# A change to a kernel

A Trainium2 kernel in raw Bass. Each change is traced through the code before it is run; then its result is given, and at the end why.

## The inputs

The reference program's inputs, by name, type and shape:

~~~text
x: float32 [32, 112, 256]
ctx_768: float32 [32, 375, 192]
L0_xattn_Wq: float32 [256, 512]
L0_xattn_Wk: float32 [192, 512]
L0_xattn_Wv: float32 [192, 512]
L0_xattn_Wout: float32 [512, 256]
L0_xattn_bout: float32 [256]
L0_ffn_Wr: float32 [256, 8]
L0_ffn_rb: float32 [8]
L0_ffn_W1: float32 [8, 256, 512]
L0_ffn_W2: float32 [8, 512, 256]
L0_ffn_W3: float32 [8, 256, 512]
L0_ffn_Ws1: float32 [256, 512]
L0_ffn_Ws2: float32 [512, 256]
L0_ffn_Ws3: float32 [256, 512]
~~~

## The kernel

This version passes the check below. Parts that the changes do not touch are left out, as marked.

~~~python
from contextlib import ExitStack
import concourse.bass as bass
from concourse import mybir
F32 = mybir.dt.float32
F32R = mybir.dt.float32r
U32 = mybir.dt.uint32
ALU = mybir.AluOpType
ACT = mybir.ActivationFunctionType
AX = mybir.AxisListType
EPS = 1e-5
def wait(eng, sem, count):
# ... lines 12 to 29 stand in the diff
def first_unit(p, odd, last):
    if isinstance(p, int) and p == 0:
        units, split = len(PROLOGUE), len(PROLOGUE)
    else:
        before = len(PROLOGUE) - 1
        units, split = before + 24 * p, before + 1 + 22 * p
    if odd:
        names = names_of(p, False, last)
        units, split = units + len(names), split + sum(u != "wout" for u in names)
    return units, split
def unit_count(p, odd, last, name):
    return first_unit(p, odd, last)[0] + names_of(p, odd, last).index(name) + 1
def split_count(p, odd, last, name):
    names = names_of(p, odd, last)
    return first_unit(p, odd, last)[1] + sum(u != "wout" for u in names[: names.index(name)]) + 1
def bank_of(p, odd, last, name):
# ... lines 46 to 52 stand in the diff
    return unit_count(p - 1, True, False, name)
def build(nc, x, ctx, Wq, Wk, Wv, Wout, bout, Wr, rb, W1, W2, W3, Ws1, Ws2, Ws3, out):
    B, N, D = x.shape
    _, M, C = ctx.shape
    INNER = Wq.shape[1]
    HEADS, DH = 8, INNER // 8
    E, _, H = W1.shape
    TOKENS = B * N
    KR = 125
    KT = M // KR
    ME = M + 1
    CT = C - 128
    PAIRS = B // 2
    N2 = 2 * N
    assert KT * KR == M and CT == 64 and DH == 64 and D == 256 and B % 2 == 0
# ... lines 68 to 72 left out
    TC = CHUNK // 128
    MH = H // 128
# ... lines 75 to 78 left out
    x1_dram = nc.dram_tensor("x1_scratch", (TOKENS, D), F32, kind="Internal").ap()
    top = ExitStack()
    sb = lambda name, shape, dt=F32, at=top: at.enter_context(nc.sbuf_tensor(name, shape, dt))
    sem = lambda name: top.enter_context(nc.semaphore(name))
    with top:
        stage = sb("stage", [128, 4096])
        w_hi1 = sb("w_hi1", [128, PIECES * 512], F32R)
# ... lines 86 to 92 stand in the diff
        def load_expert(eng, w1, w3, w2, s):
            eng.dma_start(stage[:, 0:1024].rearrange("p (k n) -> p k n", k=2),
                          w1.rearrange("(k p) n -> p k n", p=128)).then_inc(s, 16)
            eng.dma_start(stage[:, 1024:2048].rearrange("p (k n) -> p k n", k=2),
                          w3.rearrange("(k p) n -> p k n", p=128)).then_inc(s, 16)
            eng.dma_start(stage[:, 2048:3072].rearrange("p (k n) -> p k n", k=4),
# ... lines 99 to 101 left out
def attention(nc, g):
    (x, ctx, Wq, Wk, Wv, Wout, bout, Ws1, Ws2, Ws3) = (g[k] for k in "x ctx Wq Wk Wv Wout bout Ws1 Ws2 Ws3".split())
    (N, D, M, ME, INNER, HEADS, DH, KR, KT, CT, PAIRS, N2, QSCALE) = (
        g[k] for k in "N D M ME INNER HEADS DH KR KT CT PAIRS N2 QSCALE".split())
    (stage, w_hi1, w_lo1, ident, bank, weights_in, bout_in, x1_stored, sw_hi, sw_lo, x1_dram, load_expert, PIECES) = (
        g[k] for k in "stage w_hi1 w_lo1 ident bank weights_in bout_in x1_stored sw_hi sw_lo x1_dram load_expert PIECES".split())
# ... lines 108 to 110 left out
    sem = lambda name: own.enter_context(nc.semaphore(name))
    with own:
        wq_hi, wq_lo = sb("wq_hi", [128, 2, INNER], F32R), sb("wq_lo", [128, 2, INNER], F32R)
        wk_hi, wk_lo = sb("wk_hi", [128, 2, INNER], F32R), sb("wk_lo", [128, 2, INNER], F32R)
        wv_hi, wv_lo = sb("wv_hi", [128, 2, INNER], F32R), sb("wv_lo", [128, 2, INNER], F32R)
# ... lines 116 to 122 left out
        minus_half, eps = sb("minus_half", [N, 2]), sb("eps", [N, 2])
        rstd = sb("rstd", [N, 2])
        xT_hi, xT_lo = sb("xT_hi", [128, 2, N2], F32R), sb("xT_lo", [128, 2, N2], F32R)
        ctx_in = [sb(f"ctx_in{i}", [KR, KT, 256]) for i in range(2)]
        cT_hi, cT_lo = sb("cT_hi", [128, ME], F32R), sb("cT_lo", [128, ME], F32R)
        cT_tail = sb("cT_tail", [128, ME], F32R)
        q_hi, q_lo = sb("q_hi", [128, HEADS, 2, N], F32R), sb("q_lo", [128, HEADS, 2, N], F32R)
        k_hi = [sb(f"k_hi{i}", [128, 4, ME], F32R) for i in range(2)]
        k_lo = [sb(f"k_lo{i}", [128, 4, ME], F32R) for i in range(2)]
        v_hi = [sb(f"v_hi{i}", [KR, KT, INNER], F32R) for i in range(2)]
        v_lo = [sb(f"v_lo{i}", [KR, KT, INNER], F32R) for i in range(2)]
        probs = sb("probs", [N, 4, M])
        neg_max, row_sum, inv_sum = sb("neg_max", [N, 16]), sb("row_sum", [N, 16]), sb("inv_sum", [N, 16])
        pT_hi = sb("pT_hi", [KR, 2, KT, 2, N], F32R)
        pT_lo = sb("pT_lo", [KR, 2, KT, 2, N], F32R)
        oT_hi = [sb(f"oT_hi{i}", [128, 4, N], F32R) for i in range(2)]
        oT_lo = [sb(f"oT_lo{i}", [128, 4, N], F32R) for i in range(2)]
        x_res = [sb(f"x_res{i}", [N, D]) for i in range(2)]
        x1 = [sb(f"x1_{i}", [N, D]) for i in range(2)]
        S_BANK, PT_BANK, O_BANK, U_BANK = bank[0:2], bank[2:4], bank[4], bank[5:8]
        x_loaded = sem("x_loaded")
# ... lines 144 to 149 stand in the diff
        unit_made, unit_hi, unit_done = sem("unit_made"), sem("unit_hi"), sem("unit_done")
        res_biased = sem("res_biased")
        scores_made, max_ready, exp_ready, inv_ready, probs_ready = (
# ... lines 153 to 159 stand in the diff
            return t[:, 2 * i:2 * i + 2, :] if kind == "o" else t[:, i, :]
        def staged(n, kind):
            s = stage[:, n * 512:(n + 1) * 512]
            return s.rearrange("p (k n) -> p k n", k=2) if kind == "o" else s
        def heads_of(name, half):
            first = 4 * int(name[1]) + half
            return slice(first, first + 3, 2)
        def ps_q(ps, rows):
            return ps[rows, 0:2 * N2].rearrange("p (m b n) -> p m b n", m=2, b=2)
# ... lines 169 to 179 left out
        block = own.enter_context(nc.Block())
        @block.sync
        def _(sp):
            def load_ctx(b, i):
# ... lines 184 to 203 stand in the diff
            sp.dma_start(x_res[1][:], x[1]).then_inc(res_loaded[1], 16)
            sp.wait_ge(xn_ready, 1)
            sp.dma_start(x_in[:], x_rows(2, 2)).then_inc(x_loaded, 16)
            sp.wait_ge(unit_made, PROLOGUE.index("c1") + 1)
            load_ctx(2, 0)
            sp.wait_ge(aw_hi, len(AW))
            sp.wait_ge(aw_lo, len(AW))
            load_expert(sp, Ws1, Ws3, Ws2, weights_in[1])
            def store(b, i, count):
                sp.wait_ge(unit_done, count)
                sp.dma_start(x1_dram[bass.ds(b * N, N), :], x1[i][:]).then_inc(x1_stored[i], 16)
            def body(p, last):
                first = isinstance(p, int) and p == 0
                two_more = not isinstance(p, int) or p + 2 < PAIRS
                if not last:
                    sp.wait_ge(unit_made, unit_count(p, False, last, "c1"))
                    load_ctx(2 * p + 3, 1)
                if not first:
                    store(2 * p - 1, 1, unit_count(p, False, last, "wout"))
                    sp.dma_start(x_res[1][:], batch_of(2 * p + 1)).then_inc(res_loaded[1], 16)
                if two_more:
                    sp.wait_ge(xn_ready, p + 2)
                    sp.dma_start(x_in[:], x_rows(2 * p + 4, 2)).then_inc(x_loaded, 16)
                    sp.wait_ge(unit_made, unit_count(p, True, last, "c1"))
                    load_ctx(2 * p + 4, 0)
                store(2 * p, 0, unit_count(p, True, last, "wout"))
# ... lines 230 to 236 left out
            sp.wait_ge(unit_done, unit_count(PAIRS - 1, True, True, "wout") + 1)
            sp.dma_start(x1_dram[(2 * PAIRS - 1) * N:2 * PAIRS * N, :], x1[1][:]).then_inc(x1_stored[1], 16)
            for i in range(2):
                sp.wait_ge(x1_stored[i], 16 * PAIRS)
            sp.wait_ge(sw_hi, PIECES)
            sp.wait_ge(sw_lo, PIECES)
            load_expert(sp, W1[0], W3[0], W2[0], weights_in[2])
        @block.gpsimd
        def _(pool):
            pool.memset(ident[:], 0.0).then_inc(ident_zero, 1)
            pool.memset(minus_half[:], -0.5).then_inc(consts_ready, 1)
# ... lines 248 to 254 stand in the diff
                pool.wait_ge(var_eps_ready, n)
                pool.tensor_tensor(rstd[:], var_eps[:], minus_half[:], ALU.pow).then_inc(rstd_ready, 1)
# ... lines 257 to 263 stand in the diff
            add_bout(1, 1)
            def body(p, last):
                for s in range(16):
                    pool.wait_ge(inv_ready, 16 * p + s + 1)
                    pool.tensor_tensor(probs[:, s % 4, :], probs[:, s % 4, :],
                                       inv_sum[:, s:s + 1].to_broadcast([N, M]), ALU.mult).then_inc(probs_ready, 1)
# ... lines 270 to 273 left out
                if isinstance(p, int) and p == 0:
                    pool.wait_ge(weights_in[1], 48)
                    for j in range(PIECES):
                        cols = slice(j * 512, (j + 1) * 512)
                        pool.wait_ge(sw_hi, j + 1)
                        pool.tensor_tensor(w_lo1[:, cols], stage[:, cols], w_hi1[:, cols].bitcast(F32),
                                           ALU.subtract).then_inc(sw_lo, 1)
# ... lines 281 to 288 stand in the diff
                act.wait_ge(unit_made, n_made)
                if name[0] == "x":
                    j = int(name[2])
                    act.activation(xT_hi[:, :, j * N:(j + 1) * N],
                                   ps[:, 0:2 * N].rearrange("p (k n) -> p k n", k=2), ACT.Copy).then_inc(unit_hi, 1)
                elif name == "c0":
                    act.activation(cT_hi[:, 0:M], ps[:, 0:M], ACT.Copy).then_inc(unit_hi, 1)
                elif name == "c1":
                    act.activation(cT_tail[:, 0:M], ps[:, 0:M], ACT.Copy).then_inc(unit_hi, 1)
                elif name[0] == "q":
                    for half in range(2):
                        rows, heads = slice(64 * half, 64 * half + 64), heads_of(name, half)
                        last = act.activation(q_hi[rows, heads, :, :], ps_q(ps, rows), ACT.Copy)
                    last.then_inc(unit_hi, 1)
                elif name[0] == "k":
                    act.activation(k_hi[b][:, int(name[1]), :], ps[:, 0:ME], ACT.Copy).then_inc(unit_hi, 1)
                elif name[0] == "v":
                    act.activation(v_hi[b][:, int(name[1]), :], ps[0:KR, :], ACT.Copy).then_inc(unit_hi, 1)
            for n, name in enumerate(PROLOGUE):
                unit(n + 1, name, 0, U_BANK[n % UNIT_BANKS])
            def o_part(a, j):
                act.wait_ge(o_made, a + 1)
                bk = O_BANK
                act.activation(oT_hi[j // 4][0:64, j % 4, :], bk[0:64, 0:N], ACT.Copy)
                act.activation(oT_hi[j // 4][64:128, j % 4, :], bk[64:128, N:N2], ACT.Copy).then_inc(o_hi_ready, 1)
            def slot(p, last, s, lead):
                gh = 16 * p + s
                odd = s // 8
                first = isinstance(p, int) and p == 0
                if lead:
                    act.wait_ge(max_ready, gh + 1)
                    wait(act, pT_made, gh - 3)
                    act.activation(probs[:, s % 4, :], S_BANK[s % 2][0:N, 0:M], ACT.Exp, bias=neg_max[:, s:s + 1],
# ... lines 322 to 328 stand in the diff
                if not (first and s < 2) and s < 18:
                    t = s - 2
                    act.wait_ge(pT_made, gh - 1)
                    wait(act, o_made, 8 * p + t // 2 - 1)
                    act.activation(pT_hi[:, (t // 2) % 2, :, t % 2, :],
# ... lines 334 to 340 stand in the diff
                    o_part(8 * p + s // 2 - 2, (s // 2 - 2) % 8)
            def body(p, last):
                for s in range(16):
                    slot(p, last, s, True)
                if isinstance(p, int) and p == 0:
                    act.wait_ge(weights_in[1], 48)
                    for j in range(PIECES):
                        cols = slice(j * 512, (j + 1) * 512)
                        act.activation(w_hi1[:, cols], stage[:, cols], ACT.Copy).then_inc(sw_hi, 1)
            rounds(act, body)
            for s in range(16, 19):
# ... lines 352 to 365 stand in the diff
                dve.bn_stats(stats[:, 1, :], x_in[:, 1, :]).then_inc(stats_done, 1)
                dve.wait_ge(aw_hi, 1)
                dve.wait_ge(stats_done, n)
                dve.bn_aggr(mean_var[:, 0, :], stats[:, 0, :])
                dve.bn_aggr(mean_var[:, 1, :], stats[:, 1, :]).then_inc(var_ready, 1)
            def normed(n):
                dve.wait_ge(rstd_ready, n)
                dve.wait_ge(var_ready, n)
                for j in range(2):
                    last = dve.tensor_scalar(xn[:, j, :], x_in[:, j, :], mean_var[:, j, 0:1], rstd[:, j:j + 1],
                                             ALU.subtract, ALU.mult)
# ... lines 377 to 383 stand in the diff
                dve.scalar_tensor_tensor(piece(LO[kind], kind, i)[rows], staged(n, kind)[rows],
                                         QSCALE if kind == "q" else 1.0, piece(HI[kind], kind, i)[rows].bitcast(F32),
                                         ALU.mult, ALU.subtract).then_inc(aw_lo, 1)
            def unit(n_hi, name, b, ps):
                dve.wait_ge(unit_hi, n_hi)
                if name[0] == "x":
                    cols = slice(int(name[2]) * N, (int(name[2]) + 1) * N)
                    dve.tensor_tensor(xT_lo[:, :, cols], ps[:, 0:2 * N].rearrange("p (k n) -> p k n", k=2),
                                      xT_hi[:, :, cols].bitcast(F32), ALU.subtract).then_inc(unit_done, 1)
                elif name == "c0":
                    dve.tensor_tensor(cT_lo[:, 0:M], ps[:, 0:M], cT_hi[:, 0:M].bitcast(F32), ALU.subtract).then_inc(unit_done, 1)
                elif name == "c1":
                    dve.tensor_tensor(cT_tail[64:128, 0:M], ps[64:128, 0:M], cT_tail[64:128, 0:M].bitcast(F32),
                                      ALU.subtract).then_inc(unit_done, 1)
                elif name[0] == "q":
                    for half in range(2):
                        rows, heads = slice(64 * half, 64 * half + 64), heads_of(name, half)
                        last = dve.tensor_tensor(q_lo[rows, heads, :, :], ps_q(ps, rows),
                                                 q_hi[rows, heads, :, :].bitcast(F32), ALU.subtract)
                    last.then_inc(unit_done, 1)
                elif name[0] == "k":
                    m = int(name[1])
                    dve.tensor_tensor(k_lo[b][:, m, :], ps[:, 0:ME], k_hi[b][:, m, :].bitcast(F32),
                                      ALU.subtract).then_inc(unit_done, 1)
                elif name[0] == "v":
                    t = int(name[1])
                    dve.tensor_tensor(v_lo[b][:, t, :], ps[0:KR, :], v_hi[b][:, t, :].bitcast(F32),
                                      ALU.subtract).then_inc(unit_done, 1)
            def residual(count, i, n_res, n_store, ps):
                dve.wait_ge(unit_made, count)
                dve.wait_ge(res_biased, n_res)
                wait(dve, x1_stored[i], 16 * n_store)
# ... lines 416 to 421 stand in the diff
                first = isinstance(p, int) and p == 0
                if lead:
# ... lines 424 to 439 stand in the diff
                    dve.tensor_tensor(pT_lo[:, (t // 2) % 2, :, t % 2, :],
# ... lines 441 to 458 stand in the diff
                    normed(p + 2)
            def body(p, last):
# ... lines 461 to 467 stand in the diff
        @block.tensor
        def _(pe):
            def product(o, pairs):
# ... lines 471 to 473 left out
            def unit(count, name, b, ps):
                wait(pe, unit_done, count - UNIT_BANKS)
                if name[0] == "x":
                    j = int(name[2])
                    for k in range(2):
                        mm = pe.transpose(ps[:, k * N:(k + 1) * N], xn[:, j, k * 128:(k + 1) * 128], ident[0:N, 0:N])
                elif name[0] == "c":
                    c = int(name[1]) * 128
                    for t in range(KT):
                        mm = pe.transpose(ps[:, t * KR:(t + 1) * KR], ctx_in[b][:, t, c:c + 128], ident[0:KR, 0:KR])
                elif name[0] == "q":
                    for m in range(2):
                        cols = slice((2 * int(name[1]) + m) * 128, (2 * int(name[1]) + m + 1) * 128)
                        mm = product(ps[:, m * N2:(m + 1) * N2],
                                     [(w[:, k, cols], v[:, k, :]) for k in range(2)
                                      for w, v in ((wq_hi, xT_hi), (wq_hi, xT_lo), (wq_lo, xT_hi))])
                elif name[0] == "k":
                    cols = slice(int(name[1]) * 128, int(name[1]) * 128 + 128)
                    mm = product(ps[:, 0:ME], [(wk_hi[:, 0, cols], cT_hi[:]), (wk_hi[:, 0, cols], cT_lo[:]),
                                              (wk_lo[:, 0, cols], cT_hi[:]), (wk_hi[:, 1, cols], cT_tail[:]),
                                              (wk_lo[:, 1, cols], cT_tail[:])])
                elif name[0] == "v":
                    r = slice(int(name[1]) * KR, (int(name[1]) + 1) * KR)
                    mm = product(ps[0:KR, :], [(cT_hi[:, r], wv_hi[:, 0, :]), (cT_lo[:, r], wv_hi[:, 0, :]),
                                               (cT_hi[:, r], wv_lo[:, 0, :]), (cT_tail[:, r], wv_hi[:, 1, :]),
                                               (cT_tail[:, r], wv_lo[:, 1, :])])
                elif name == "wout":
# ... lines 501 to 516 stand in the diff
                gh = 16 * p + s
                odd = bool(s // 8)
# ... lines 519 to 529 stand in the diff
                                                      (q_hi[:, h, i, :], k_lo[i][:, m, :]),
                                                      (q_lo[:, h, i, :], k_hi[i][:, m, :])]).then_inc(scores_made, 1)
                names = slots_of(p, odd, last)[s % 8] if lead else []
                def run(name):
                    count = unit_count(p, odd, last, name)
                    if name == "xt0":
                        pe.wait_ge(xn_ready, p + 2)
                    if name == "c0":
                        pe.wait_ge(ctx_loaded[0 if odd else 1], 32 * (p + 2 if odd else p + 1))
                    if name == "k0":
# ... lines 540 to 545 stand in the diff
                if names:
                    run(names[0])
                if not (first and s < 2) and s < 18:
                    t = s - 2
                    pe.wait_ge(probs_ready, gh - 1)
                    wait(pe, pT_ready, gh - 3)
                    for kt in range(KT):
# ... lines 553 to 560 stand in the diff
                    i, m = j // 4, j % 4
                    pe.wait_ge(pT_ready, 2 * a + 2)
                    if m == 0:
                        pe.wait_ge(unit_done, kv_count(p, i == 1, last, "v2"))
                    wait(pe, o_ready, a)
                    vh, vl, cols = v_hi[i], v_lo[i], slice(m * 128, (m + 1) * 128)
                    pt = [t[:, j % 2, :, :, :].rearrange("p t e n -> p t (e n)") for t in (pT_hi, pT_lo)]
                    product(O_BANK[:, 0:N2],
# ... lines 569 to 576 left out
            n = unit_count(PAIRS - 1, True, True, "wout") + 1
            pe.wait_ge(o_ready, 8 * PAIRS)
            unit(n, "wout", 1, U_BANK[(n - 1) % UNIT_BANKS])
def experts(nc, g):
# ... lines 581 to 583 left out
    (stage, w_hi1, w_lo1, ident, bank, weights_in, load_expert) = (
        g[k] for k in "stage w_hi1 w_lo1 ident bank weights_in load_expert".split())
    own = ExitStack()
    sb = lambda name, shape, dt=F32: own.enter_context(nc.sbuf_tensor(name, shape, dt))
    sem = lambda name: own.enter_context(nc.semaphore(name))
    with own:
# ... lines 590 to 595 left out
        var_eps, rstd, minus_half = sb("var_eps2", [128, TC]), sb("rstd2", [128, TC]), sb("minus_half2", [128, TC])
# ... lines 597 to 616 left out
        x1_loaded = [sem(f"x1_loaded{c}") for c in range(CHUNKS)]
        router_in = sem("router_in")
        consts = sem("consts2")
        stats_done, var_ready, var_eps_ready, rstd_ready, xn_ready = (
            sem(n + "2") for n in "stats_done var_ready var_eps_ready rstd_ready xn_ready".split())
        xT_made, xT_hi_ready, xT_ready = sem("xT_made"), sem("xT_hi_ready"), sem("xT_ready")
        wr_hi_ready, wr_ready = sem("wr_hi_ready"), sem("wr_ready")
        logits_made, logits_ready = sem("logits_made"), sem("logits_ready")
        route = sem("route")
        chosen_ready, chosen_exp = sem("chosen_ready"), sem("chosen_exp")
        a3_made, a1_made = sem("a3_made"), sem("a1_made")
        tanh_ready, gate_ready, hidden_ready = sem("tanh_ready"), sem("gate_ready"), sem("hidden_ready")
        h_hi_ready, h_ready = sem("h_hi_ready"), sem("h_ready")
        y_made, y_added = sem("y_made"), sem("y_added")
        piece_hi, piece_lo = sem("piece_hi"), sem("piece_lo")
        out_stored = sem("out_stored")
# ... lines 633 to 672 left out
        def _(pool):
            pool.memset(minus_half[:], -0.5).then_inc(consts, 1)
# ... lines 675 to 678 left out
            def rstd_of(c):
                pool.wait_ge(var_ready, c + 1)
                pool.tensor_scalar(var_eps[:], mean_var[:, :, 1], EPS, 1.0, ALU.add, ALU.mult).then_inc(var_eps_ready, 1)
                pool.wait_ge(var_eps_ready, c + 1)
                pool.tensor_tensor(rstd[:], var_eps[:], minus_half[:], ALU.pow).then_inc(rstd_ready, 1)
            def lo_of_hidden(n, s):
                for m in range(MH):
                    pool.wait_ge(h_hi_ready, MH * n + m + 1)
                    pool.tensor_tensor(hT_lo[s][:, m, :], hidden[:, m % 2, :], hT_hi[s][:, m, :].bitcast(F32),
                                       ALU.subtract).then_inc(h_ready, 1)
            def lo_of_piece(n, j, buf):
                pool.wait_ge(piece_hi, PIECES * n + j + 1)
                cols = bass.ds(j * 512, 512)
                pool.tensor_tensor(w_lo[buf][:, cols], stage[:, cols], w_hi[buf][:, cols].bitcast(F32),
                                   ALU.subtract).then_inc(piece_lo, 1)
# ... lines 694 to 706 left out
        def _(act):
# ... lines 708 to 719 left out
            def hi_of_piece(n, j, buf):
                if not isinstance(j, int) or j == 0:
                    act.wait_ge(weights_in[2], 48 * (n + 1))
                cols = bass.ds(j * 512, 512)
                act.activation(w_hi[buf][:, cols], stage[:, cols], ACT.Copy).then_inc(piece_hi, 1)
# ... lines 725 to 741 left out
        def _(dve):
            dve.wait_ge(wr_hi_ready, 1)
            dve.tensor_tensor(wr_lo[:], wr[:], wr_hi[:].bitcast(F32), ALU.subtract).then_inc(wr_ready, 1)
# ... lines 745 to 753 left out
            def normed(c):
                dve.wait_ge(rstd_ready, c + 1)
                wait(dve, xT_made, 2 * c)
                for t in range(TC):
                    last = dve.tensor_scalar(xn[:, t, :], acc[:, c * TC + t, :], mean_var[:, t, 0:1],
                                             rstd[:, t:t + 1], ALU.subtract, ALU.mult)
                last.then_inc(xn_ready, 1)
            def lo_of_x(c):
                for k in range(2):
                    cols = slice(c * CHUNK, (c + 1) * CHUNK)
                    dve.wait_ge(xT_hi_ready, 2 * c + k + 1)
                    dve.tensor_tensor(xT_lo[:, k, cols], X_BANK[k][:], xT_hi[:, k, cols].bitcast(F32),
# ... lines 766 to 772 stand in the diff
                                  RSCALE, None, ALU.mult).then_inc(logits_ready, 1)
                dve.wait_ge(logits_ready, c + 1)
# ... lines 775 to 780 stand in the diff
                last.then_inc(route, 1)
                link(3 * c + 2)
                for i in range(c * TC, (c + 1) * TC):
                    last = dve.max_index(top_at[:, i, :], top[:, i, :], biased[:, i, :])
                last.then_inc(route, 1)
            def units(n, s):
                for m in range(MH):
                    count = MH * n + m + 1
                    dve.wait_ge(tanh_ready, count)
                    wait(dve, hidden_ready, count - 1)
                    dve.scalar_tensor_tensor(gate[:], tanh[:, m % 2, :], 1.0, H_BANK[0][m % 2][:],
                                             ALU.add, ALU.mult).then_inc(gate_ready, 1)
                    dve.wait_ge(gate_ready, count)
                    dve.wait_ge(a1_made, count)
                    wait(dve, h_ready, count - 2)
# ... lines 796 to 805 left out
            def shares():
# ... lines 807 to 826 left out
                for i in range(2):
                    last = dve.tensor_tensor(chosen[:, i, :], chosen[:, i, :], most[:], ALU.subtract)
# ... lines 829 to 832 left out
                dve.reciprocal(total_inv[:], total[:]).then_inc(route, 1)
# ... lines 834 to 848 left out
            normed(0)
            lo_of_x(0)
            for c in range(CHUNKS):
# ... lines 852 to 861 stand in the diff
                    add_y(c - 1, c - 1, 0)
            def step(n, c, buf, e, k, prev, last):
                units(n, None)
# ... lines 865 to 930 left out
def kernel(**inputs):
# ... lines 932 to 937 left out
    for name in _INS:
        a = _np.ascontiguousarray(inputs[name])
        arrays[f"in_{name}"] = a
        args.append(nc.dram_tensor(f"in_{name}", a.shape, _mybir.dt.from_np(a.dtype), kind="ExternalInput").ap())
    out = nc.dram_tensor("out_0", inputs["x"].shape, _mybir.dt.float32, kind="ExternalOutput").ap()
# ... lines 943 to 945 left out
~~~

## The check

Each version is built for the chip and then run in the instruction-level simulator with its race detector on. The run must end, and the outputs must be finite and agree with the reference within bounds. A version can fail by a data race, a semaphore race, a deadlock, NaN or inf, wrong values, a read of memory that it has not written, or a refusal by the build. The simulator fills memory that was never written with NaN and refuses most reads of bytes that still belong to an earlier tile.

## Change 1, to the kernel above

~~~diff
--- before.py
+++ after.py
@@ -12,18 +12,16 @@
     if not isinstance(count, int) or count > 0:
         eng.wait_ge(sem, count)
 UNIT_BANKS = 3
-PROLOGUE = ["xt0", "xt1", "c0", "c1", "k0", "k1", "k2", "k3", "v0", "v1", "q0", "v2", "q1"]
-EVEN = [["c0", "c1"], ["k0", "k1"], ["k2"], ["k3", "v0"], ["v1"], ["wout"], ["v2"], ["xt0", "xt1"]]
-ODD = [["c0", "c1"], ["k0", "k1"], ["k2"], ["k3", "v0"], ["v1"], ["wout", "q0"], ["v2"], ["q1"]]
+PROLOGUE = ["c0", "c1", "k0", "k1", "k2", "k3", "v0", "xt0", "xt1", "v1", "q0", "v2"]
+EVEN = [["c0"], ["c1", "q1"], ["k0"], ["k1", "k2"], ["v0"], ["k3", "wout"], ["v1"], ["v2", "xt0", "xt1"]]
+ODD = [["c0"], ["c1"], ["k0"], ["k1", "k2"], ["v0"], ["k3", "wout"], ["q0"], ["v1", "v2"]]
 def slots_of(p, odd, last):
     full = ODD if odd else EVEN
     drop = set()
     if not odd and isinstance(p, int) and p == 0:
         drop.add("wout")
     if last:
-        drop |= {"xt0", "xt1"}
-        if odd:
-            drop |= set(PROLOGUE)
+        drop |= set(PROLOGUE) if odd else {"xt0", "xt1"}
     return [[u for u in slot if u not in drop] for slot in full]
 def names_of(p, odd, last):
     return [u for slot in slots_of(p, odd, last) for u in slot]
@@ -46,7 +44,7 @@
     q = p if isinstance(p, int) else 1
     return (unit_count(q, odd, last, name) - 1) % UNIT_BANKS
 def kv_count(p, odd, last, name):
-    if odd:
+    if odd or name == "q1":
         return unit_count(p, False, last, name)
     if isinstance(p, int) and p == 0:
         return PROLOGUE.index(name) + 1
@@ -86,7 +84,7 @@
         w_lo1 = sb("w_lo1", [128, PIECES * 512], F32R)
         ident = sb("ident", [128, 128])
         bank = [top.enter_context(nc.psum_tensor(f"bank{i}", [128, 512], F32)) for i in range(8)]
-        weights_in = [sem(f"weights_in{i}") for i in range(3)]
+        weights_in = [None, sem("weights_in1"), sem("weights_in2")]
         bout_in = sem("bout_in")
         x1_stored = [sem("x1_stored0"), sem("x1_stored1")]
         sw_hi, sw_lo = sem("sw_hi"), sem("sw_lo")
@@ -144,6 +142,8 @@
         ctx_loaded = [sem("ctx_loaded0"), sem("ctx_loaded1")]
         res_loaded = [sem("res_loaded0"), sem("res_loaded1")]
         consts_ready, ident_zero = sem("consts_ready"), sem("ident_zero")
+        ident_ready = sem("ident_ready")
+        aw_in = {kind: sem(f"aw_in_{kind}") for kind in "kvqo"}
         aw_hi, aw_lo = sem("aw_hi"), sem("aw_lo")
         stats_done, var_ready, var_eps_ready, rstd_ready, xn_ready = (
             sem(n) for n in "stats_done var_ready var_eps_ready rstd_ready xn_ready".split())
@@ -153,7 +153,8 @@
             sem(n) for n in "scores_made max_ready exp_ready inv_ready probs_ready".split())
         pT_made, pT_hi_ready, pT_ready = sem("pT_made"), sem("pT_hi_ready"), sem("pT_ready")
         o_made, o_hi_ready, o_ready = sem("o_made"), sem("o_hi_ready"), sem("o_ready")
-        AW = [("q", 0), ("q", 1), ("k", 0), ("k", 1), ("v", 0), ("v", 1), ("o", 0), ("o", 1)]
+        AW = [("k", 0), ("k", 1), ("v", 0), ("v", 1), ("q", 0), ("q", 1), ("o", 0), ("o", 1)]
+        AW_LOADS = {"k": 48, "v": 48, "q": 32, "o": 16}
         HI = {"q": wq_hi, "k": wk_hi, "v": wv_hi, "o": wo_hi}
         LO = {"q": wq_lo, "k": wk_lo, "v": wv_lo, "o": wo_lo}
         def piece(t, kind, i):
@@ -184,20 +185,20 @@
                 rows = ctx_rows(b)
                 sp.dma_start(ctx_in[i][:, :, 0:192], rows).then_inc(ctx_loaded[i], 16)
                 sp.dma_start(ctx_in[i][:, :, 192:256], rows[:, :, 128:192]).then_inc(ctx_loaded[i], 16)
-            def load_weight(w, n, split_rows):
-                sp.dma_start(stage[:, n * 512:(n + 1) * 512], w[0:128, :]).then_inc(weights_in[0], 16)
+            def load_weight(w, n, kind, split_rows):
+                sp.dma_start(stage[:, n * 512:(n + 1) * 512], w[0:128, :]).then_inc(aw_in[kind], 16)
                 if split_rows:
-                    sp.dma_start(stage[0:64, (n + 1) * 512:(n + 2) * 512], w[128:192, :]).then_inc(weights_in[0], 16)
-                    sp.dma_start(stage[64:128, (n + 1) * 512:(n + 2) * 512], w[128:192, :]).then_inc(weights_in[0], 16)
+                    sp.dma_start(stage[0:64, (n + 1) * 512:(n + 2) * 512], w[128:192, :]).then_inc(aw_in[kind], 16)
+                    sp.dma_start(stage[64:128, (n + 1) * 512:(n + 2) * 512], w[128:192, :]).then_inc(aw_in[kind], 16)
                 else:
-                    sp.dma_start(stage[:, (n + 1) * 512:(n + 2) * 512], w[128:256, :]).then_inc(weights_in[0], 16)
+                    sp.dma_start(stage[:, (n + 1) * 512:(n + 2) * 512], w[128:256, :]).then_inc(aw_in[kind], 16)
+            load_ctx(0, 0)
             sp.dma_start(x_in[:], x_rows(0, 2)).then_inc(x_loaded, 16)
-            load_ctx(0, 0)
-            load_weight(Wk, 2, True)
-            load_weight(Wv, 4, True)
-            load_weight(Wq, 0, False)
+            load_weight(Wk, 0, "k", True)
+            load_weight(Wv, 2, "v", True)
+            load_weight(Wq, 4, "q", False)
             sp.dma_start(stage[:, 3072:4096].rearrange("p (k n) -> p k n", k=4),
-                         Wout.rearrange("(k p) n -> p k n", p=128)).then_inc(weights_in[0], 16)
+                         Wout.rearrange("(k p) n -> p k n", p=128)).then_inc(aw_in["o"], 16)
             sp.dma_start(bout_sb[:], bout.rearrange("(o d) -> o d", o=1).to_broadcast([N, D])).then_inc(bout_in, 16)
             load_ctx(1, 1)
             sp.dma_start(x_res[0][:], x[0]).then_inc(res_loaded[0], 16)
@@ -248,7 +249,15 @@
             pool.memset(eps[:], EPS).then_inc(consts_ready, 1)
             pool.wait_ge(ident_zero, 1)
             pool.affine_select(out=ident[:], in_=ident[:], compare_op=ALU.not_equal, fill=1.0, base=0,
-                               pattern=[[-1, 128]], channel_multiplier=1).then_inc(consts_ready, 1)
+                               pattern=[[-1, 128]], channel_multiplier=1).then_inc(ident_ready, 1)
+            for t in (q_hi, q_lo):
+                for half in range(2):
+                    pool.memset(t[64 * half:64 * half + 64, :, :, :].rearrange(
+                        "p (m e) b n -> p m e (b n)", e=2)[:, :, 1 - half, :].bitcast(F32), 0.0).then_inc(consts_ready, 1)
+            pool.memset(wk_lo[64:128, 1, :].bitcast(F32), 0.0).then_inc(consts_ready, 1)
+            pool.memset(wv_lo[64:128, 1, :].bitcast(F32), 0.0).then_inc(consts_ready, 1)
+            for t in (cT_hi, cT_lo, cT_tail):
+                pool.memset(t[:, M:ME].bitcast(F32), 0.0).then_inc(consts_ready, 1)
             def rstd_of(n):
                 pool.wait_ge(var_ready, n)
                 pool.tensor_tensor(var_eps[:], mean_var[:, :, 1], eps[:], ALU.add).then_inc(var_eps_ready, 1)
@@ -257,7 +266,7 @@
             def add_bout(i, n):
                 pool.wait_ge(res_loaded[i], 16 * n)
                 pool.tensor_tensor(x_res[i][:], x_res[i][:], bout_sb[:], ALU.add).then_inc(res_biased, 1)
-            pool.wait_ge(consts_ready, 12)
+            pool.wait_ge(consts_ready, 11)
             rstd_of(1)
             pool.wait_ge(bout_in, 16)
             add_bout(0, 1)
@@ -281,8 +290,8 @@
             rounds(pool, body)
         @block.scalar
         def _(act):
-            act.wait_ge(weights_in[0], 16 * 9)
             for n, (kind, i) in enumerate(AW):
+                act.wait_ge(aw_in[kind], AW_LOADS[kind])
                 act.activation(piece(HI[kind], kind, i), staged(n, kind), ACT.Copy,
                                scale=QSCALE if kind == "q" else 1.0).then_inc(aw_hi, 1)
             def unit(n_made, name, b, ps):
@@ -322,7 +331,7 @@
                                    accum_out=row_sum[:, s:s + 1]).then_inc(exp_ready, 1)
                 names = [u for u in slots_of(p, bool(odd), last)[s % 8]] if lead else []
                 for n, name in enumerate(names):
-                    if n == 1 or name == "wout":
+                    if n > 0 or name == "wout":
                         continue
                     unit(unit_count(p, bool(odd), last, name), name, 1 - odd,
                          U_BANK[bank_of(p, bool(odd), last, name)])
@@ -334,7 +343,7 @@
                                    PT_BANK[t % 2][0:KR, 0:KT * N].rearrange("p (t n) -> p t n", t=KT),
                                    ACT.Copy).then_inc(pT_hi_ready, 1)
                 for n, name in enumerate(names):
-                    if n == 1 and name != "wout":
+                    if n > 0 and name != "wout":
                         unit(unit_count(p, bool(odd), last, name), name, 1 - odd,
                              U_BANK[bank_of(p, bool(odd), last, name)])
                 if s % 2 == 0 and not (first and s < 4):
@@ -352,14 +361,6 @@
                 slot(PAIRS - 1, True, s, False)
         @block.vector
         def _(dve):
-            for t in (q_hi, q_lo):
-                for half in range(2):
-                    dve.memset(t[64 * half:64 * half + 64, :, :, :].rearrange(
-                        "p (m e) b n -> p m e (b n)", e=2)[:, :, 1 - half, :].bitcast(F32), 0.0).then_inc(consts_ready, 1)
-            dve.memset(wk_lo[64:128, 1, :].bitcast(F32), 0.0).then_inc(consts_ready, 1)
-            dve.memset(wv_lo[64:128, 1, :].bitcast(F32), 0.0).then_inc(consts_ready, 1)
-            for t in (cT_hi, cT_lo, cT_tail):
-                dve.memset(t[:, M:ME].bitcast(F32), 0.0).then_inc(consts_ready, 1)
             def statistics(n):
                 dve.wait_ge(x_loaded, 16 * n)
                 dve.bn_stats(stats[:, 0, :], x_in[:, 0, :])
@@ -377,7 +378,6 @@
                 last.then_inc(xn_ready, 1)
             statistics(1)
             normed(1)
-            dve.wait_ge(weights_in[0], 16 * 9)
             for n, (kind, i) in enumerate(AW):
                 dve.wait_ge(aw_hi, n + 1)
                 rows = slice(0, 64) if kind in "kv" and i == 1 else slice(0, 128)
@@ -416,6 +416,13 @@
                 dve.tensor_tensor(x1[i][:], ps[0:N, 0:D], x_res[i][:], ALU.add).then_inc(unit_done, 1)
             for n, name in enumerate(PROLOGUE):
                 unit(n + 1, name, 0, U_BANK[n % UNIT_BANKS])
+            def run(p, odd, last, name):
+                ps = U_BANK[bank_of(p, odd, last, name)]
+                if name == "wout":
+                    residual(unit_count(p, odd, last, name), 0 if odd else 1,
+                             2 * p + 1 if odd else 2 * p, p if odd else p - 1, ps)
+                else:
+                    unit(split_count(p, odd, last, name), name, 0 if odd else 1, ps)
             def slot(p, last, s, lead):
                 gh = 16 * p + s
                 odd = bool(s // 8)
@@ -424,16 +431,26 @@
                     dve.wait_ge(scores_made, gh + 1)
                     dve.tensor_reduce(neg_max[:, s:s + 1], S_BANK[s % 2][0:N, 0:M], AX.X, ALU.max,
                                       negate=True).then_inc(max_ready, 1)
+                if s == 0 and not first:
+                    for name in ODD[7][1:]:
+                        run(p - 1, True, False, name)
+                elif 0 < s <= 16 and not (last and s == 16):
+                    was_odd = (s - 1) // 8 == 1
+                    for name in slots_of(p, was_odd, last)[(s - 1) % 8][1:]:
+                        run(p, was_odd, last, name)
+                if lead:
+                    dve.wait_ge(exp_ready, gh + 1)
+                    dve.reciprocal(inv_sum[:, s:s + 1], row_sum[:, s:s + 1]).then_inc(inv_ready, 1)
+                if s % 2 == 1 and not (first and s < 5):
+                    j = ((s - 1) // 2 - 2) % 8
+                    dve.wait_ge(o_hi_ready, 8 * p + (s - 1) // 2 - 1)
+                    dve.tensor_tensor(oT_lo[j // 4][0:64, j % 4, :], O_BANK[0:64, 0:N],
+                                      oT_hi[j // 4][0:64, j % 4, :].bitcast(F32), ALU.subtract)
+                    dve.tensor_tensor(oT_lo[j // 4][64:128, j % 4, :], O_BANK[64:128, N:N2],
+                                      oT_hi[j // 4][64:128, j % 4, :].bitcast(F32), ALU.subtract).then_inc(o_ready, 1)
                 names = slots_of(p, odd, last)[s % 8] if lead else []
-                def run(name):
-                    ps = U_BANK[bank_of(p, odd, last, name)]
-                    if name == "wout":
-                        residual(unit_count(p, odd, last, name), 0 if odd else 1,
-                                 2 * p + 1 if odd else 2 * p, p if odd else p - 1, ps)
-                    else:
-                        unit(split_count(p, odd, last, name), name, 0 if odd else 1, ps)
                 if names:
-                    run(names[0])
+                    run(p, odd, last, names[0])
                 if not (first and s < 2) and s < 18:
                     t = s - 2
                     dve.wait_ge(pT_hi_ready, gh - 1)
@@ -441,18 +458,6 @@
                                       PT_BANK[t % 2][0:KR, 0:KT * N].rearrange("p (t n) -> p t n", t=KT),
                                       pT_hi[:, (t // 2) % 2, :, t % 2, :].bitcast(F32),
                                       ALU.subtract).then_inc(pT_ready, 1)
-                if lead:
-                    dve.wait_ge(exp_ready, gh + 1)
-                    dve.reciprocal(inv_sum[:, s:s + 1], row_sum[:, s:s + 1]).then_inc(inv_ready, 1)
-                if len(names) > 1:
-                    run(names[1])
-                if s % 2 == 0 and not (first and s < 4):
-                    j = (s // 2 - 2) % 8
-                    dve.wait_ge(o_hi_ready, 8 * p + s // 2 - 1)
-                    dve.tensor_tensor(oT_lo[j // 4][0:64, j % 4, :], O_BANK[0:64, 0:N],
-                                      oT_hi[j // 4][0:64, j % 4, :].bitcast(F32), ALU.subtract)
-                    dve.tensor_tensor(oT_lo[j // 4][64:128, j % 4, :], O_BANK[64:128, N:N2],
-                                      oT_hi[j // 4][64:128, j % 4, :].bitcast(F32), ALU.subtract).then_inc(o_ready, 1)
                 if s == 1 and lead and not last:
                     statistics(p + 2)
                 if s == 4 and lead and not last:
@@ -461,7 +466,7 @@
                 for s in range(16):
                     slot(p, last, s, True)
             rounds(dve, body)
-            for s in range(16, 19):
+            for s in range(16, 20):
                 slot(PAIRS - 1, True, s, False)
             n = unit_count(PAIRS - 1, True, True, "wout") + 1
             residual(n, 1, 2 * PAIRS, PAIRS - 1, U_BANK[(n - 1) % UNIT_BANKS])
@@ -501,16 +506,20 @@
                     mm = product(ps[0:N, 0:D], [(o[b][:, k, :], w[:, k, :]) for k in range(4)
                                                 for o, w in ((oT_hi, wo_hi), (oT_lo, wo_hi), (oT_hi, wo_lo))])
                 mm.then_inc(unit_made, 1)
-            pe.wait_ge(consts_ready, 12)
+            pe.wait_ge(ident_ready, 1)
             for n, name in enumerate(PROLOGUE):
                 if name == "xt0":
                     pe.wait_ge(xn_ready, 1)
                 if name == "c0":
                     pe.wait_ge(ctx_loaded[0], 32)
                 if name == "k0":
-                    pe.wait_ge(aw_lo, len(AW))
+                    pe.wait_ge(consts_ready, 11)
+                    pe.wait_ge(aw_lo, 2)
                     pe.wait_ge(unit_done, n)
+                if name == "v0":
+                    pe.wait_ge(aw_lo, 4)
                 if name == "q0":
+                    pe.wait_ge(aw_lo, 6)
                     pe.wait_ge(unit_done, PROLOGUE.index("xt1") + 1)
                 unit(n + 1, name, 0, U_BANK[n % UNIT_BANKS])
             def slot(p, last, s, lead):
@@ -519,11 +528,9 @@
                 first = isinstance(p, int) and p == 0
                 h = s % 8
                 if lead:
-                    if s < 8:
-                        pe.wait_ge(unit_done, kv_count(p, False, last, "q0" if h < 4 else "q1"))
-                        pe.wait_ge(unit_done, kv_count(p, False, last, "k3"))
-                    else:
-                        pe.wait_ge(unit_done, kv_count(p, True, last, f"k{h // 2}"))
+                    if s in (0, 4):
+                        pe.wait_ge(unit_done, kv_count(p, False, last, f"q{s // 4}"))
+                    pe.wait_ge(unit_done, kv_count(p, odd, last, f"k{h // 2}"))
                     wait(pe, exp_ready, gh - 1)
                     i, m = int(odd), h // 2
                     product(S_BANK[s % 2][0:N, 0:ME], [(q_hi[:, h, i, :], k_hi[i][:, m, :]),
@@ -540,6 +547,8 @@
                         pe.wait_ge(unit_done, count - 1)
                     if name == "q0":
                         pe.wait_ge(unit_done, unit_count(p, False, last, "xt1"))
+                    if name == "wout" and first:
+                        pe.wait_ge(aw_lo, 8)
                     if name == "wout":
                         pe.wait_ge(o_ready, 8 * p + 4 if odd else 8 * p)
                     unit(count, name, 0 if odd else 1, U_BANK[bank_of(p, odd, last, name)])
@@ -553,8 +562,8 @@
                         mm = pe.transpose(PT_BANK[t % 2][0:KR, kt * N:(kt + 1) * N],
                                           probs[:, t % 4, kt * KR:(kt + 1) * KR], ident[0:N, 0:N])
                     mm.then_inc(pT_made, 1)
-                if len(names) > 1:
-                    run(names[1])
+                for name in names[1:]:
+                    run(name)
                 if s % 2 == 0 and not (first and s < 4):
                     a = 8 * p + s // 2 - 2
                     j = (s // 2 - 2) % 8
@@ -766,7 +775,7 @@
                                       ALU.subtract).then_inc(xT_ready, 1)
             def link(count):
                 dve.wait_ge(route, count)
-            def routing(c):
+            def take_logits(c):
                 t = slice(c * TC, (c + 1) * TC)
                 dve.wait_ge(logits_made, c + 1)
                 dve.tensor_scalar(logits[:, t, :], X_BANK[0][:, 0:TC * E].rearrange("p (t e) -> p t e", e=E),
@@ -775,6 +784,7 @@
                 dve.tensor_tensor(biased[:, t, :], logits[:, t, :],
                                   rb_sb[:].rearrange("p (o e) -> p o e", o=1).to_broadcast([128, TC, E]),
                                   ALU.add).then_inc(route, 1)
+            def routing(c):
                 link(3 * c + 1)
                 for i in range(c * TC, (c + 1) * TC):
                     last = dve.max(top[:, i, :], biased[:, i, :])
@@ -852,10 +862,11 @@
                 if c + 1 < CHUNKS:
                     statistics(c + 1)
                     normed(c + 1)
+                take_logits(c)
                 units(c, c % 2)
-                routing(c)
                 if c + 1 < CHUNKS:
                     lo_of_x(c + 1)
+                routing(c)
                 if c == 0:
                     dve.wait_ge(consts, 3)
                 else:
~~~

### Trace

1. Hunks in order.
- Schedule tables: PROLOGUE loses q1 (12 units); q1 moves to EVEN slot 1; EVEN slot 7 has three units; `kv_count` sends q1 to the even half.
- `weights_in[0]` gives way to `aw_in[kind]`, with AW in order k, v, q, o; new `ident_ready`.
- Nine memsets move from DVE to Pool; `consts_ready` waits become 11.
- ACT: per-kind waits; `n > 0`.
- DVE: weight wait dropped; second units deferred one slot; `o_ready` part moved to odd s; tail runs to s=19.
- PE: split `aw_lo` waits; score waits; `names[1:]`.
- Experts: `take_logits` split from `routing`.

2. Counts in the unchanged `first_unit`. New EVEN holds 12 names, ODD 11 (old: 12 and 12). For p≥1: `before = 11`, units `11 + 24p`, split `12 + 22p`.
- Made in p=0: prologue 12, EVEN without wout 11 (counts 13..23), ODD 11 (24..34). Total 34.
- `first_unit(1, False)` gives 11+24 = 35. The constant 24 assumed 12+12; the sum is now 23.
- Split: p=0 makes 12 + 11 + 10 = 33; the formula gives 12+22 = 34.
- With the old tables: 13+11+12 = 36 = 12+24, so the constants fitted exactly. Now every p≥1 count is p too high.

3. Recount of the tables. Old EVEN: c0 c1 k0 k1 k2 k3 v0 v1 wout v2 xt0 xt1 = 12. New EVEN adds q1: c0 c1 q1 k0 k1 k2 v0 k3 wout v1 v2 xt0 xt1 = 13. Step 2 miscounted. New ODD: c0 c1 k0 k1 k2 v0 k3 wout q0 v1 v2 = 11. Sum 24. p=0: 12 + 12 + 11 = 35 = 11+24. Split: 12+12+10 = 34 = 12+22. The counts agree; banks repeat because 24 mod 3 = 0.

4. Numbering. p=0 even: c0 13, c1 14, q1 15, k0 16, k1 17, k2 18, v0 19, k3 20, v1 21, v2 22, xt0 23, xt1 24. Odd: c0 25, c1 26, k0 27, k1 28, k2 29, v0 30, k3 31, wout 32, q0 33, v1 34, v2 35. p=1 even: c0 36, c1 37, q1 38, k0 39.

5. Weight loads. k and v: three DMAs each, 48; q two, 32; o one, 16. Each semaphore is waited at its full total only. Stage pieces 0,1 = Wk, 2,3 = Wv, 4,5 = Wq match AW. DVE reads `staged(n)` after `aw_hi ≥ n+1`, which ACT raises after `aw_in`. `weights_in[0]` has no printed use left.

6. Constants. Pool: minus_half, eps, 4 + 2 + 3 memsets = 11. PE waits `ident_ready` before c0, 11 before k0. ACT writes all of `wk_hi`; in piece 1 DVE writes `wk_lo` rows 0:64, Pool rows 64:128: disjoint. All operands are SBUF, legal for Pool.

7. Prologue. k0 waits `unit_done ≥ 2` (c0, c1). `aw_lo` 2, 4, 6 cover k, v, q; `aw_lo ≥ 8` precedes the first wout. `statistics` waits `aw_hi ≥ 1`, reachable. q0 waits `unit_done ≥ 9` (xt1).

8. q1 at even slot 1: are `xT_hi`/`xT_lo` ready, and not overwritten? p=0: xt1 = 9 waited at q0. p=1: q0(33) waited xt1(24). New xt0 (23) is made on PE after q1, and ACT's write follows `unit_made`. q1 overwrites heads 4..7: the last reader, scores s=15 of the previous pair, precedes q1 on PE, and matmuls complete in order (the Trainium skill, TensorE: Matmul & The Clock Gate). Scores s=4 wait `unit_done ≥ 15`.

9. k0 waits `unit_done ≥ count-1`: even k0 = 16 needs q1 done, which covers c1. PE slot 2 waits; DVE runs c1... c1 is `names[0]` in slot 1, q1 is deferred to slot 2, after `scores_made ≥ 3` and before `exp_ready`. PE issues scores s=2 before k0, needing `exp_ready ≥ 1` and prologue k1. ACT does q1 in slot 1 after pT_made; reachable. No cycle.

10. Overwriting k/v while read. Even half writes buffer 1: previous odd readers. v_hi[1] is read by O products j=4..7; j=6 at s=0, j=7 at s=2 of the next pair. v0 is at slot 4, after. Odd half writes buffer 0: k0 at s=10, after scores s≤7; v0 at s=12; j=3 product at s=10. Ordered through PE order. Scores s=8 need even k0; s=14 need k3. In order.

11. Slot 7 even with v2(22), xt0(23), xt1(24). PE: v2 waits done ≥19, xt0 ≥20, xt1 ≥21. DVE: v0(19) slot 4, k3 slot 5, v1 slot 6, v2 slot 7. p≥1: wout deferred to slot 6, then v1; counts fit. PE slot 8: scores, then c0(25) waits done ≥22, done in DVE slot 7. c1(26) at s=9 waits 23, DVE slot 8. Reachable.

12. Do `unit_done` increments stay in count order? Deferred units run before the next slot's first unit: yes. Odd slot 7 v2 runs at next s=0 through `run(p - 1, True, False, name)`. For integer p=1, p-1=0: split 34. For a symbolic p, `bank_of` uses q=1, same banks. v2 is needed by O j=0 at s=4 (`kv_count ... "v2"`). Closed. On the last pair, odd drops PROLOGUE names, leaving wout in slot 5 as `names[0]`; slot 7 is empty.

13. O bank. PE product a at even s = 2a+4 waits `o_ready ≥ a`. ACT o_part at the same s. DVE now at s+1 waits `o_hi_ready ≥ a+1`: s=5 gives 8p+1, j=0. Tail s=17, 19 give j=6... s=17: (8-2)=6, s=19: 7; s=1: j=6, s=3: j=7 for the previous pair, with counts 8p-1 and 8p. PE makes a=8p-2 at s=0, 8p-1 at s=2; tail s=16, 18. Matches. wout at even slot 5 waits `o_ready ≥ 8p` (DVE s=3); at s=13 waits 8p+4 (j=3, DVE s=11). Overwrite of oT[1] j=4 at s=12, of oT[0] j=0 at s=4 next pair: both after wout made in PE order.

14. Reciprocal moved earlier: still behind `exp_ready`. DVE slot s waits exp gh+1, ACT needs `max_ready` (done) and pT_made gh-3. pT_ready gh-1 comes at slot end; PE's O product at s=4 waits pT_ready 2 (DVE slot 3). PE wout in slot 5 (p≥1) is after the transpose; fine.

15. Experts. `take_logits(c)` reads X_BANK[0] before `units`, `lo_of_x(c+1)` follows as before. `route` increments: biased(c) is 3c+1; routing(c) precedes take_logits(c+1), order kept. Does take_logits before `units(c)` deadlock? It depends on PE making logits c before needing DVE's units of c, and on what orders the xT(c+1) transposes against the logits read. The PE code is left out.

16. No fault follows from printed lines. The riskiest new access is PE's k0 reading `wk_lo` and the cT pad zeroed by Pool, closed by `pe.wait_ge(consts_ready, 11)`. The experts reorder rests on omitted lines. The forecast is a pass.

Verdict before the run: it passes the check (chance of passing: 62 in 100).

### Result

The version failed with a data race.

~~~text
RaceCondition: Serialization hazard (Pool instruction with Q7 core 4 writing SBUF partitions 64-79 then Pool instruction with Q7 core 0 writing SBUF partitions 64-79): the earlier instruction is Pool instruction #9 and engine Pool is only synchronized with Pool instructions through #5 when the current instruction issues; two Q7 cores both reading, or both writing, the same 16 SBUF partitions at the same time can corrupt data and hang the Pool engine (seen on trn2 hardware). Make the Pool engine wait for the earlier instruction's completion before it issues the current one.
Earlier instruction:
I-204 :  PL TensorScalarAffineSelect out=[dt.float32@ident_set:[[128, 128], [1, 128]]] in=[R[Pool_val_1065353216_205], dt.float32@ident_set:[[128, 128], [1, 128]]] base=0 pattern=[[-1, 128]] channel_multiplier=1 compare_op=AluOpType.not_equal fill_value=nan  update:S[ident_ready]++1
Current instruction:
I-208 :  PL Memset out=[dt.float32@q_hi_set+114688:[[1792, 64], [448, 4], [1, 224]]] mode=Const constant=0  update:S[consts_ready]++1
~~~

## Trying a fix

Q7 cores are counted from the operand's start partition. `affine_select` on `ident`, Pool instruction #9, starts at 0, so core 4 writes partitions 64-79. The moved memset of `q_hi`, half 1, starts at 64, so core 0 writes them. Pool has waited only on `ident_zero`, which covers instructions through #5; the [N, 2] constants of 112 rows are also unwaited. The same slip returns where `cT_hi`, starting at 0, follows the `q_hi`, `q_lo`, `wk_lo` and `wv_lo` memsets starting at 64. Trace step 6 checked only memory space and disjoint bytes. A repair can put a completion wait wherever a 16-partition group changes core: `ident_ready` 1 and `consts_ready` 2 before the loop, then `consts_ready` 2 + 4 + 2 = 8 before `cT_hi`. Waits keep the memsets on Pool.

~~~diff
--- before.py
+++ after.py
@@ -251,4 +251,6 @@
             pool.affine_select(out=ident[:], in_=ident[:], compare_op=ALU.not_equal, fill=1.0, base=0,
                                pattern=[[-1, 128]], channel_multiplier=1).then_inc(ident_ready, 1)
+            pool.wait_ge(ident_ready, 1)
+            pool.wait_ge(consts_ready, 2)
             for t in (q_hi, q_lo):
                 for half in range(2):
@@ -257,4 +259,5 @@
             pool.memset(wk_lo[64:128, 1, :].bitcast(F32), 0.0).then_inc(consts_ready, 1)
             pool.memset(wv_lo[64:128, 1, :].bitcast(F32), 0.0).then_inc(consts_ready, 1)
+            pool.wait_ge(consts_ready, 8)
             for t in (cT_hi, cT_lo, cT_tail):
                 pool.memset(t[:, M:ME].bitcast(F32), 0.0).then_inc(consts_ready, 1)
~~~

The waits separate all three runs of memsets. Between them the half-0 memsets use cores 0-3 on partitions 0-63 and the half-1 memsets cores 0-3 on 64-127, so no 16-partition group changes core. Every awaited increment is issued earlier on Pool, and later ones follow the wait, so neither deadlock nor semaphore race arises. The total stays 11. The remaining risk is a second fault in the reordered slots or in the partly hidden expert code. Chance of passing: 83 in 100.

The patched version passed the check.

The run confirms that the patched version passes; it was not run on a chip. The waits cure the fault and keep the memsets on Pool. They give up some overlap between its cores, and the first also holds the half-0 memsets, which need no such wait. No run tested the wait for 8 alone. "Trace step 6 checked only memory space and disjoint bytes" is false: it also counted 11 increments and checked PE's waits.

## Why change 1 failed

The deciding rule comes from the message: two Q7 cores must not write the same 16 partitions at once. It concerns partitions, not bytes, so it holds although `ident` and `q_hi` do not overlap. The Trainium skill, GPSIMD Engine Reference, agrees that consecutive Pool instructions are no barrier between cores.

In the original kernel these memsets ran on DVE, so Pool had no write starting at partition 64 behind the select. The message says that such an overlap can corrupt data and hang the Pool engine, and that this was seen on trn2 hardware.

The trace in hindsight. Step 6 stopped too early at "All operands are SBUF, legal for Pool", which is true of the memory and says nothing of order. It assumed that Pool writes to different tensors need no order, and never compared each memset with its Pool neighbours. The next Pool wait in the diff is `pool.wait_ge(consts_ready, 11)`, after all of the memsets. The existing `pool.wait_ge(ident_zero, 1)` showed that Pool must wait on itself. For these memsets step 16 then examined only PE's later read of the zeros, so its "No fault follows from printed lines" and its forecast of a pass were false.

Step 9 uses the counts of p=0, where scores s=2 do need `exp_ready ≥ 1` and prologue k1; but in p=0 ACT's q1 in slot 1 follows no `pT_made` wait, since `not (first and s < 2)` skips it, and that wait comes only from p=1 on. Step 2's miscount was corrected in step 3.

To carry over. When writes are moved onto Pool, compare each one's start partition with the unwaited Pool instructions before it. Here that is a write starting at partition 64 behind a full-partition write, or the reverse; writes that share no partitions need no such wait.
